# A change to a kernel

A Trainium2 kernel in raw Bass. Each change is traced through the code before it is run; then its result is given, and at the end why.

## The inputs

The reference program's inputs, by name, type and shape:

~~~text
x: float32 [2, 1024, 256]
itok_B_0_63: int32 [2]
itok_B_0_2: int32 [2]
L0_cond_W: float32 [64, 256, 256]
L0_cond_b: float32 [64, 256]
L1_cond_wi: float32 [5, 256, 1024]
L1_cond_wo: float32 [5, 1024, 256]
L1_cond_swi: float32 [2, 256, 1024]
L1_cond_swo: float32 [2, 1024, 256]
L1_cond_g1: float32 [768, 256]
L1_cond_g2: float32 [256, 3]
~~~

## The kernel

This version passes the check below. Parts that the changes do not touch are left out, as marked.

~~~python
from contextlib import ExitStack
import concourse.bass as bass
from concourse import mybir
P = 128
F32 = mybir.dt.float32
F32R = mybir.dt.float32r
I32 = mybir.dt.int32
ALU = mybir.AluOpType
ACT = mybir.ActivationFunctionType
AX = mybir.AxisListType
TOK = 512
DC = 2
# ... lines 13 to 21 stand in the diff
SPLIT = S4 + P
PLAIN = A22 + P
PAIRS = [((0, 0), (0, 1)), ((1, 1), (1, 0)), ((0, 0), (1, 0)), ((1, 1), (0, 1))]
# ... lines 25 to 30 stand in the diff
def build(nc, x_t, cat_w, cat_b, mlp_w, mlp_ids, cat_ids, g1, g2, out_t):
    B, _, _, S = x_t.shape
    D = DC * P
    HALVES = S // TOK
    CATS = cat_w.shape[0]
    BANKS = mlp_w.shape[0]
    EXPERTS = BANKS - SHARED
    assert B == 2 and HALVES == 2
    with ExitStack() as ctx:
        def sb(name, shape, dt=F32, within=ctx):
            return within.enter_context(nc.sbuf_tensor(name, shape, dt))
        def psum(name):
            return ctx.enter_context(nc.psum_tensor(name, [P, TOK], F32))
        def sem(name):
            return ctx.enter_context(nc.semaphore(name))
        x1 = sb("x1", [P, B, HALVES, DC, TOK])
        part_hi = sb("part_hi", [P, len(PARTS), TOK], F32R)
        part_lo = sb("part_lo", [P, len(PARTS), TOK], F32R)
        t_raw = sb("t_raw", [P, 4, TOK])
        t_hi = sb("t_hi", [P, 2, 4, TOK], F32R)
        t_lo = sb("t_lo", [P, 2, 4, TOK], F32R)
        staged = sb("staged", [P, 2, RAW])
        m_hi = sb("m_hi", [P, SLOTS, SPLIT], F32R)
        m_lo = sb("m_lo", [P, SLOTS, SPLIT], F32R)
        kept = sb("kept", [P, 3, TOK])
        g1_sb = sb("g1_sb", [P, 3 * DC, D])
        g2_sb = sb("g2_sb", [P, DC, 3])
        bias = sb("bias", [P, B, DC])
        ones = sb("ones", [P, P])
        gate_part = sb("gate_part", [P, B, D])
        gate_h = sb("gate_h", [P, B * DC])
        logit_half = sb("logit_half", [P, B, 3])
        logit_part = sb("logit_part", [P, B, 3])
        neg_max = sb("neg_max", [P, B])
        exps = sb("exps", [P, B, 3])
# ... lines 66 to 71 stand in the diff
            w_raw = sb("w_raw", [P, B, DC * D], F32, early)
            w_hi = sb("w_hi", [P, B, DC * D], F32R, early)
            w_lo = sb("w_lo", [P, B, DC * D], F32R, early)
        y = sb("y", [P, KEPT, 2, DC * TOK])
        h_hi = sb("h_hi", [P, 2, 4, TOK], F32R)
        h_lo = sb("h_lo", [P, 2, 4, TOK], F32R)
        acc = [[psum(f"acc{s}{d}") for d in range(DC)] for s in range(2)]
        chain = psum("chain")
        left = psum("left")
        right = psum("right")
# ... lines 82 to 90 stand in the diff
        x_first_hi = sem("x_first_hi")
        x_split = [[sem(f"x_split{b}{t}") for t in range(HALVES)] for b in range(B)]
        w_hi_ready = sem("w_hi_ready")
        w_split = [sem(f"w_split{b}") for b in range(B)]
        layer0_done = sem("layer0_done")
        x1_ready = sem("x1_ready")
        part_hi_ready = sem("part_hi_ready")
        part_split = sem("part_split")
        b12_hi_ready = sem("b12_hi_ready")
        b12_split = sem("b12_split")
        t_ready = sem("t_ready")
        t_hi_ready = sem("t_hi_ready")
        t_split = sem("t_split")
        sums_ready = sem("sums_ready")
        m_hi_ready = sem("m_hi_ready")
        m_split = sem("m_split")
        direct_done = sem("direct_done")
        chain_done = sem("chain_done")
        left_done = sem("left_done")
        right_done = sem("right_done")
        kept_ready = sem("kept_ready")
        hidden_ready = sem("hidden_ready")
        h_hi_ready = sem("h_hi_ready")
        h_split = sem("h_split")
        outputs_done = sem("outputs_done")
        y_first = sem("y_first")
        y_second = sem("y_second")
# ... lines 118 to 125 left out
        added = [[sem(f"added{b}{t}") for t in range(HALVES)] for b in range(B)]
        last_added = sem("last_added")
        out_written = sem("out_written")
        def x1_part(b, t, d):
            return x1[:, b, t, d, :]
        def x1_tile(b, t):
            return x1[:, b, t, :, :].rearrange("p d n -> p (d n)")
        def x_part(tensor, b, t, d):
            return tensor[:, b, t, d, :]
        def y_part(q, side, d):
# ... lines 136 to 149 stand in the diff
            return 8 * j + DC * (i + 1)
        def acc_done(q, side, d):
            return 8 * (q * GROUPS + GROUPS - 1) + 4 * side + DC + d + 1
        block = ctx.enter_context(nc.Block())
        @block.sync
# ... lines 155 to 165 stand in the diff
                    bank = bass.ds(mlp, 1)
# ... lines 167 to 176 stand in the diff
            for b in range(B):
                sp.wait_ge(added[b][0], 3)
                sp.dma_start(out_t[b, :, :, 0:TOK], x1[:, b, 0, :, :]).then_inc(out_written, 16)
            for n, (b, t) in enumerate(PAIRS[PASSES[-1][1]]):
                for d in range(DC):
                    sp.wait_ge(last_added, n * DC + d + 1)
                    sp.dma_start(out_t[b, :, d, t * TOK:(t + 1) * TOK], x1_part(b, t, d)).then_inc(out_written, 16)
            sp.wait_ge(out_written, 16 * (B + 2 * DC))
        @block.gpsimd
# ... lines 186 to 211 stand in the diff
                if pair:
                    pool.wait_ge(t_split, 4 * pair)
                subtract(t1, x1_part(c, u, 0), x1_part(b, t, 0)).then_inc(t_ready, 1)
                pool.wait_ge(t_ready, 4 * pair + 1)
                subtract(t2, x1_part(c, u, 1), t1).then_inc(t_ready, 1)
                subtract(t3, x1_part(c, u, 1), x1_part(c, u, 0)).then_inc(t_ready, 1)
                pool.wait_ge(t_ready, 4 * pair + 2)
                subtract(t4, x1_part(b, t, 1), t2).then_inc(t_ready, 1)
            def split_sums(pair):
# ... lines 221 to 237 stand in the diff
                    pool.wait_ge(x1_ready, 8)
                    pair_sums(pair)
                if j in (4, 7, 11):
# ... lines 241 to 257 stand in the diff
                nc.scalar.copy(part_hi[:, n, :], x1_part(b, t, d)).then_inc(part_hi_ready, 1)
            def keep(j, n):
                act.wait_ge(chain_done, before(j, 4) + n + 1)
                if j > DIRECT:
                    act.wait_ge(hidden_ready, before(j, 3))
                nc.scalar.copy(kept[:, n, :], chain[:]).then_inc(kept_ready, 1)
            def hidden_hi(j, i):
# ... lines 265 to 271 stand in the diff
                    act.wait_ge(hidden_ready, before(j, 3) + {0: 1, 2: 2, 3: 3}[i])
                nc.scalar.activation(h_hi[:, j % 2, i, :], hidden[i][:], ACT.Relu).then_inc(h_hi_ready, 1)
            def t_hi_of(pair, i):
                if pair >= 2:
# ... lines 276 to 328 stand in the diff
                for pair, first in ((1, 2), (2, 5), (3, 9)):
                    if j in (first, first + 1):
                        for n in range((j - first) * 2, (j - first) * 2 + 2):
                            t_hi_of(pair, n)
                if j == 4 * GROUPS + 3:
                    act.wait_ge(logits_done, 1)
                    act.wait_ge(neg_max_ready, 1)
                    for b in range(B):
                        nc.scalar.activation(exps[:, b, :], left[:, 8 + b * 3:11 + b * 3], ACT.Exp, bias=neg_max[:, b:b + 1],
                                             accum_out=exp_sum[:, b:b + 1]).then_inc(exps_ready, 1)
        @block.vector
        def _(dve):
            def subtract(out, a, b):
                return nc.vector.tensor_tensor(out, a, b, ALU.subtract)
            def make_x1(b, t, d):
                dve.wait_ge(layer0_done, b * 4 + t * DC + d + 1)
                nc.vector.scalar_tensor_tensor(out=x1_part(b, t, d), in0=acc[t][d][:], scalar=bias[:, b, d:d + 1],
                                               in1=x1_part(b, t, d), op0=ALU.add, op1=ALU.add).then_inc(x1_ready, 1)
            def part_lo_of(n):
# ... lines 348 to 354 stand in the diff
            def add_kept(out, product, n):
                nc.vector.tensor_tensor(out[:], product[:], kept[:, n, :], ALU.add).then_inc(hidden_ready, 1)
            def gate_partial(q):
                kind, pair = PASSES[q]
                for side, (b, t) in enumerate(PAIRS[pair]):
                    if t:
                        continue
                    for d in range(DC):
                        row = g1_sb[:, kind * DC + d, :]
                        first_token = y[:, q, side, d * TOK:d * TOK + 1]
                        if side == 0:
                            dve.wait_ge(y_first, q * DC + d + 1)
                        else:
                            dve.wait_ge(y_second, q * DC + d + 1)
# ... lines 369 to 371 left out
                        else:
                            dve.wait_ge(gate_sums, gate_count[0])
                            nc.vector.scalar_tensor_tensor(out=gate_part[:, b, :], in0=row, scalar=first_token,
                                                           in1=gate_part[:, b, :], op0=ALU.mult, op1=ALU.add
# ... lines 376 to 378 left out
            def gate_logits():
                dve.wait_ge(gate_hidden_done, 1)
                nc.vector.tensor_scalar(gate_h[:], left[:, 0:B * DC], 0.0, None, ALU.max).then_inc(gate_steps, 1)
# ... lines 382 to 385 left out
                for b in range(B):
                    dve.wait_ge(gate_steps, b + 2)
                    nc.vector.scalar_tensor_tensor(out=logit_part[:, b, :], in0=g2_sb[:, 1, :],
                                                   scalar=gate_h[:, b * DC + 1:b * DC + 2], in1=logit_half[:, b, :],
                                                   op0=ALU.mult, op1=ALU.add).then_inc(gate_steps, 1)
            def gate_max():
                dve.wait_ge(logits_done, 1)
                nc.vector.tensor_reduce(neg_max[:], left[:, 8:8 + B * 3].rearrange("p (b k) -> p b k", b=B), AX.X, ALU.max,
# ... lines 394 to 401 left out
            def add_tile(q, side):
                kind, pair = PASSES[q]
                b, t = PAIRS[pair][side]
                if kind and t == 0:
                    dve.wait_ge(added[b][t], kind)
                nc.vector.scalar_tensor_tensor(out=x1_tile(b, t), in0=y[:, q, side, :], scalar=mix[:, b, kind:kind + 1],
                                               in1=x1_tile(b, t), op0=ALU.mult, op1=ALU.add).then_inc(added[b][t], 1)
            def add_acc(q, side, d):
                kind, pair = PASSES[q]
                b, t = PAIRS[pair][side]
                dve.wait_ge(outputs_done, acc_done(q, side, d))
                if kind == 1:
                    dve.wait_ge(added[b][t], 1)
                else:
                    dve.wait_ge(added[b][t], 2 + d)
# ... lines 417 to 434 stand in the diff
            part_lo_of(1)
            make_x1(0, 1, 0)
            make_x1(0, 1, 1)
# ... lines 438 to 479 stand in the diff
                if j % GROUPS == 1 and 0 <= q < KEPT:
                    gate_partial(q)
                if j == KEPT * GROUPS + 2:
                    gate_logits()
                if j == KEPT * GROUPS + 3:
                    gate_max()
                    gate_softmax()
                    add_tile(0, 1)
                    add_tile(1, 0)
                if j == KEPT * GROUPS + 5:
                    add_tile(0, 0)
                    add_tile(1, 1)
                if j == KEPT * GROUPS + 6:
                    add_tile(2, 0)
                    add_tile(2, 1)
                if j == KEPT * GROUPS + 7:
                    add_tile(3, 0)
                    add_tile(3, 1)
            for side in range(2):
                for d in range(DC):
                    add_acc(len(PASSES) - 1, side, d)
        @block.tensor
        def _(pe):
            def three(out, w, at, slot, hi, lo, start, stop):
                for n, (half, moving) in enumerate(((m_hi, hi), (m_hi, lo), (m_lo, hi))):
                    last = nc.tensor.matmul(out[:], half[:, slot, at:at + P], moving, start=(start and n == 0),
# ... lines 506 to 543 stand in the diff
                else:
                    moving = (t_sum(1, 0), part(2))
                three(hidden[i], m_hi, blocks[0], slot, *moving[0], True, False)
                three(hidden[i], m_hi, blocks[1], slot, *moving[1], False, True).then_inc(direct_done, 1)
            def product(j, n):
                q = j // GROUPS
                pair = PASSES[q][1]
                alpha, beta = PAIRS[pair]
# ... lines 552 to 559 stand in the diff
                if n == 2:
                    if j == KEPT * GROUPS + 3:
                        pe.wait_ge(gate_steps, 1)
                    if j == KEPT * GROUPS + 4:
                        pe.wait_ge(neg_max_ready, 1)
                        pe.wait_ge(exps_ready, B)
                    three(left, m_hi, A12, slot, *part(part_no(alpha, 1)), True, True).then_inc(left_done, 1)
# ... lines 567 to 577 stand in the diff
                        pe.wait_ge(t_split, 4 * pair + 3)
                    pe.wait_ge(kept_ready, before(j, 3) + 2)
                    three(chain, m_hi, S3, slot, *t_sum(pair, 2), False, True).then_inc(chain_done, 1)
                if n == 4:
                    if new_pair:
                        pe.wait_ge(t_split, 4 * pair + 4)
                    pe.wait_ge(kept_ready, before(j, 3) + 3)
                    three(chain, m_hi, A22, slot, *t_sum(pair, 3), False, True).then_inc(chain_done, 1)
                if n == 3:
# ... lines 587 to 600 stand in the diff
                    elif q <= KEPT:
                        pe.wait_ge((y_first, y_second)[side], (q - 1) * DC + d + 1)
                    else:
                        b, t = PAIRS[PASSES[q][1]][side]
                        pe.wait_ge(added[b][t], 2 + d)
                last = three(acc[side][d], m_hi, WO + f * D + d * P, j % SLOTS,
                             h_hi[:, j % 2, i, :], h_lo[:, j % 2, i, :], first, final)
                last.then_inc(outputs_done, 1)
# ... lines 609 to 633 stand in the diff
                product(j, 6)
                product(j, 5)
                output(j - 1, 1)
                product(j, 7)
                output(j - 1, 2)
                output(j - 1, 3)
                if j == KEPT * GROUPS + 2:
                    pe.wait_ge(h_split, 4 * j + NTH[0])
                    pe.wait_ge(gate_sums, 12)
                    for b in range(B):
                        for d in range(DC):
                            last = nc.tensor.matmul(left[:, b * DC + d:b * DC + d + 1], gate_part[:, b, d * P:(d + 1) * P],
                                                    ones[:, 0:1], start=True, stop=True)
                    last.then_inc(gate_hidden_done, 1)
                if j == KEPT * GROUPS + 3:
                    pe.wait_ge(h_split, 4 * j + NTH[0])
                    pe.wait_ge(gate_steps, 1 + 2 * B)
                    nc.tensor.matmul(left[:, 8:8 + B * 3], ones[:], logit_part[:].rearrange("p b k -> p (b k)"),
# ... lines 652 to 654 left out
                for u in range(4, 8):
                    output(j - 1, u)
            for u in range(8):
                output(N - 1, u)
def kernel(x, itok_B_0_63, itok_B_0_2, L0_cond_W, L0_cond_b, L1_cond_wi, L1_cond_wo, L1_cond_swi, L1_cond_swo,
           L1_cond_g1, L1_cond_g2):
    import numpy as np
    import concourse.bacc as bacc
    from concourse.bass_utils import run_bass_kernel_spmd
    B, S, D = x.shape
    E, _, F = L1_cond_wi.shape
    K = F // (2 * P)
    def feature_major(a, axis):
        a = np.asarray(a)
        return np.swapaxes(a.reshape(*a.shape[:axis], -1, P, *a.shape[axis + 1:]), axis, axis + 1)
    wi = np.concatenate([np.asarray(L1_cond_wi), np.asarray(L1_cond_swi)])
    wo = np.concatenate([np.asarray(L1_cond_wo), np.asarray(L1_cond_swo)])
# ... lines 672 to 678 stand in the diff
        "cat_b": feature_major(L0_cond_b, 1),
        "mlp_w": mlp_w,
        "mlp_ids": np.asarray(itok_B_0_2)[None],
        "cat_ids": np.asarray(itok_B_0_63)[None],
        "g1": feature_major(L1_cond_g1, 0),
        "g2": feature_major(L1_cond_g2, 0),
    }
    arrays = {name: np.ascontiguousarray(a) for name, a in arrays.items()}
    nc = bacc.Bacc("TRN2", target_bir_lowering=False, num_devices=1)
# ... lines 688 to 693 left out
    return np.ascontiguousarray(got.transpose(0, 3, 2, 1)).reshape(B, S, D)
~~~

## The check

Each version is built for the chip and then run in the instruction-level simulator with its race detector on. The run must end, and the outputs must be finite and agree with the reference within bounds. A version can fail by a data race, a semaphore race, a deadlock, NaN or inf, wrong values, a read of memory that it has not written, or a refusal by the build. The simulator fills memory that was never written with NaN and refuses most reads of bytes that still belong to an earlier tile.

## Change 1, to the kernel above

~~~diff
--- before.py
+++ after.py
@@ -13,9 +13,9 @@
 SHARED = 2
 GROUPS = 4
 DIRECT = 2
-WARMUP = 18
+WARMUP = 16
 SLOTS = 3
-RAW_A21, RAW_WO, RAW_A11, RAW_A12, RAW_A22, RAW_S = 0, 128, 640, 768, 896, 1024
+RAW_A21, RAW_S = 896, 1024
 RAW = RAW_S + 4 * P
 WO, A11, A12, A22, S1, S2, S3, S4 = 0, 512, 640, 768, 896, 1024, 1152, 1280
 A21 = S1
@@ -25,6 +25,7 @@
 PASSES = [(0, 0), (0, 1), (1, 2), (2, 2), (1, 3), (2, 3)]
 KEPT = 4
 N = len(PASSES) * GROUPS
+PAD = 40
 PARTS = [(0, 0, 0), (0, 0, 1), (0, 1, 1), (1, 1, 0), (1, 1, 1), (1, 0, 1)]
 ORDER = [0, 2, 1, 3]
 NTH = [1, 3, 2, 4]
@@ -66,6 +67,8 @@
         exp_sum = sb("exp_sum", [P, B])
         inv_sum = sb("inv_sum", [P, B])
         mix = sb("mix", [P, B, 3])
+        table = sb("table", [P, 1])
+        sb("fill", [P, PAD])
         with ExitStack() as early:
             x_hi = sb("x_hi", [P, B, HALVES, DC, TOK], F32R, early)
             x_lo = sb("x_lo", [P, B, HALVES, DC, TOK], F32R, early)
@@ -82,9 +85,10 @@
         corner = psum("corner")
         hidden = [left, chain, corner, right]
         x_loaded = [[[sem(f"x_loaded{b}{t}{d}") for d in range(DC)] for t in range(HALVES)] for b in range(B)]
-        w_loaded = [sem(f"w_loaded{b}") for b in range(B)]
+        w_loaded = [[sem(f"w_loaded{b}{d}") for d in range(DC)] for b in range(B)]
         bias_loaded = sem("bias_loaded")
         staged_loaded = [sem(f"staged_loaded{i}") for i in range(2)]
+        wo_loaded = [sem(f"wo_loaded{i}") for i in range(DIRECT)]
         g_loaded = sem("g_loaded")
         ones_ready = sem("ones_ready")
         x_hi_ready = [sem(f"x_hi_ready{b}") for b in range(B)]
@@ -136,14 +140,23 @@
             return y[:, q, side, d * TOK:(d + 1) * TOK]
         def part_no(tile, d):
             return PARTS.index((*tile, d))
-        def load_x(eng, b):
-            for t in range(HALVES):
-                for d in range(DC):
-                    eng.dma_start(x1_part(b, t, d), x_t[b][:, d, t * TOK:(t + 1) * TOK]).then_inc(x_loaded[b][t][d], 16)
+        def load_x(eng, b, t):
+            for d in range(DC):
+                eng.dma_start(x1_part(b, t, d), x_t[b][:, d, t * TOK:(t + 1) * TOK]).then_inc(x_loaded[b][t][d], 16)
+        def group_weights(bank, j, columns):
+            return mlp_w[bank, j % GROUPS:j % GROUPS + 1, :, columns].rearrange("a p n -> p (a n)")
         def load_group(eng, bank, j):
-            eng.dma_start(staged[:, j % 2, 0:RAW_S],
-                          mlp_w[bank, j % GROUPS:j % GROUPS + 1].rearrange("a k p n -> p (a k n)")
-                          ).then_inc(staged_loaded[j % 2], 16)
+            if j < DIRECT:
+                eng.dma_start(staged[:, j % 2, A11:RAW_S], group_weights(bank, j, slice(A11, RAW_S))).then_inc(staged_loaded[j % 2], 16)
+                eng.dma_start(staged[:, j % 2, WO:A11], group_weights(bank, j, slice(WO, A11))).then_inc(wo_loaded[j], 16)
+            else:
+                eng.dma_start(staged[:, j % 2, 0:RAW_S], group_weights(bank, j, slice(0, RAW_S))).then_inc(staged_loaded[j % 2], 16)
+        def nth(j, i):
+            return i + 1 if j < DIRECT else NTH[i]
+        def first_part(j):
+            return j + 1 if j < DIRECT else 2 * j + 1
+        def second_part(j):
+            return DIRECT + j + 1 if j < DIRECT else 2 * j + 2
         def before(j, each):
             return (j - DIRECT) * each
         def tile_used(j, i):
@@ -155,11 +168,11 @@
         def _(sp):
             def load_layer0(b):
                 cat = sp.value_load(cat_ids[0:1, b:b + 1], min_val=0, max_val=CATS - 1)
-                sp.dma_start(w_raw[:, b, :], cat_w[bass.ds(cat, 1)].rearrange("a p d n -> p (a d n)")).then_inc(w_loaded[b], 16)
+                for d in range(DC):
+                    sp.dma_start(w_raw[:, b, d * D:(d + 1) * D], cat_w[bass.ds(cat, 1), :, d].rearrange("a p n -> p (a n)")
+                                 ).then_inc(w_loaded[b][d], 16)
                 sp.dma_start(bias[:, b, :], cat_b[bass.ds(cat, 1)].rearrange("a p d -> p (a d)")).then_inc(bias_loaded, 16)
             load_layer0(0)
-            load_x(sp, 1)
-            load_layer0(1)
             for q, (kind, _) in enumerate(PASSES):
                 if kind == 0:
                     mlp = sp.value_load(mlp_ids[0:1, q:q + 1], min_val=0, max_val=EXPERTS - 1)
@@ -167,10 +180,13 @@
                 else:
                     bank = slice(EXPERTS + kind - 1, EXPERTS + kind)
                 for j in range(q * GROUPS, (q + 1) * GROUPS):
-                    if j < 2:
-                        continue
-                    sp.wait_ge(m_split, 2 * (j - 1))
+                    if j >= 2:
+                        sp.wait_ge(m_split, second_part(j - 2))
                     load_group(sp, bank, j)
+                    if j == 1:
+                        for t in range(HALVES):
+                            load_x(sp, 1, t)
+                        load_layer0(1)
                 if q == 0:
                     sp.dma_start(g1_sb[:], g1).then_inc(g_loaded, 16)
                     sp.dma_start(g2_sb[:], g2).then_inc(g_loaded, 16)
@@ -186,26 +202,26 @@
         def _(pool):
             def subtract(out, a, b):
                 return nc.gpsimd.tensor_tensor(out, a, b, ALU.subtract)
+            def split_first(j, second):
+                at, to = (WO, A11) if second else (A11, RAW_S)
+                pool.wait_ge(m_hi_ready, second_part(j) if second else first_part(j))
+                subtract(m_lo[:, j % SLOTS, at:to], staged[:, j % 2, at:to], m_hi[:, j % SLOTS, at:to].bitcast(F32)).then_inc(m_split, 1)
             def split_group(j):
                 raw = staged[:, j % 2, :]
                 pool.wait_ge(staged_loaded[j % 2], 16 * (j // 2 + 1))
-                a21, a11, a12, a22 = (raw[:, at:at + P] for at in (RAW_A21, RAW_A11, RAW_A12, RAW_A22))
+                a11, a12, a22, a21 = (raw[:, at:at + P] for at in (A11, A12, A22, RAW_A21))
                 s1, s2, s3, s4 = (raw[:, RAW_S + i * P:RAW_S + (i + 1) * P] for i in range(4))
-                if j >= DIRECT:
-                    n = before(j, 4)
-                    nc.gpsimd.tensor_tensor(s1, a21, a22, ALU.add).then_inc(sums_ready, 1)
-                    subtract(s3, a11, a21).then_inc(sums_ready, 1)
-                    pool.wait_ge(sums_ready, n + 1)
-                    subtract(s2, s1, a11).then_inc(sums_ready, 1)
-                    pool.wait_ge(sums_ready, n + 3)
-                    subtract(s4, a12, s2).then_inc(sums_ready, 1)
-                pool.wait_ge(m_hi_ready, 2 * j + 1)
-                subtract(m_lo[:, j % SLOTS, 0:PLAIN], raw[:, RAW_WO:RAW_S], m_hi[:, j % SLOTS, 0:PLAIN].bitcast(F32)).then_inc(m_split, 1)
-                pool.wait_ge(m_hi_ready, 2 * j + 2)
-                if j >= DIRECT:
-                    subtract(m_lo[:, j % SLOTS, S1:SPLIT], raw[:, RAW_S:RAW], m_hi[:, j % SLOTS, S1:SPLIT].bitcast(F32)).then_inc(m_split, 1)
-                else:
-                    subtract(m_lo[:, j % SLOTS, A21:A21 + P], a21, m_hi[:, j % SLOTS, A21:A21 + P].bitcast(F32)).then_inc(m_split, 1)
+                n = before(j, 4)
+                nc.gpsimd.tensor_tensor(s1, a21, a22, ALU.add).then_inc(sums_ready, 1)
+                subtract(s3, a11, a21).then_inc(sums_ready, 1)
+                pool.wait_ge(sums_ready, n + 1)
+                subtract(s2, s1, a11).then_inc(sums_ready, 1)
+                pool.wait_ge(sums_ready, n + 3)
+                subtract(s4, a12, s2).then_inc(sums_ready, 1)
+                pool.wait_ge(m_hi_ready, first_part(j))
+                subtract(m_lo[:, j % SLOTS, 0:PLAIN], raw[:, 0:PLAIN], m_hi[:, j % SLOTS, 0:PLAIN].bitcast(F32)).then_inc(m_split, 1)
+                pool.wait_ge(m_hi_ready, second_part(j))
+                subtract(m_lo[:, j % SLOTS, S1:SPLIT], raw[:, RAW_S:RAW], m_hi[:, j % SLOTS, S1:SPLIT].bitcast(F32)).then_inc(m_split, 1)
             def pair_sums(pair):
                 (b, t), (c, u) = PAIRS[pair]
                 t1, t2, t3, t4 = (t_raw[:, i, :] for i in range(4))
@@ -221,17 +237,16 @@
                 for i in range(4):
                     pool.wait_ge(t_hi_ready, 4 * pair + i + 1)
                     subtract(t_lo[:, pair % 2, i, :], t_raw[:, i, :], t_hi[:, pair % 2, i, :].bitcast(F32)).then_inc(t_split, 1)
-            for t in range(HALVES):
-                for d in range(DC):
-                    pool.wait_ge(x_hi_ready[1], t * DC + d + 1)
-                    subtract(x_part(x_lo, 1, t, d), x1_part(1, t, d), x_part(x_hi, 1, t, d).bitcast(F32)).then_inc(x_split[1][t], 1)
-            pool.wait_ge(w_hi_ready, 2)
-            subtract(w_lo[:, 1, :], w_raw[:, 1, :], w_hi[:, 1, :].bitcast(F32)).then_inc(w_split[1], 1)
-            split_group(0)
-            split_group(1)
+            split_first(0, False)
+            split_first(1, False)
+            for d in range(DC):
+                pool.wait_ge(x_hi_ready[1], d + 1)
+                subtract(x_part(x_lo, 1, 0, d), x1_part(1, 0, d), x_part(x_hi, 1, 0, d).bitcast(F32)).then_inc(x_split[1][0], 1)
+            split_first(0, True)
+            split_first(1, True)
             pool.wait_ge(x1_ready, 4)
             pair_sums(0)
-            for j in range(2, N):
+            for j in range(DIRECT, N):
                 split_group(j)
                 if j in (3, 5, 9):
                     pair = (3, 5, 9).index(j) + 1
@@ -241,17 +256,27 @@
                     split_sums((4, 7, 11).index(j) + 1)
         @block.scalar
         def _(act):
+            def split_first_hi(j, second):
+                at, to = (WO, A11) if second else (A11, RAW_S)
+                if second:
+                    act.wait_ge(wo_loaded[j], 16)
+                else:
+                    act.wait_ge(staged_loaded[j % 2], 16)
+                nc.scalar.copy(m_hi[:, j % SLOTS, at:to], staged[:, j % 2, at:to]).then_inc(m_hi_ready, 1)
             def split_hi(j):
                 if j >= SLOTS:
                     act.wait_ge(outputs_done, tile_used(j - SLOTS, 3))
                 act.wait_ge(staged_loaded[j % 2], 16 * (j // 2 + 1))
-                nc.scalar.copy(m_hi[:, j % SLOTS, 0:PLAIN], staged[:, j % 2, RAW_WO:RAW_S]).then_inc(m_hi_ready, 1)
+                nc.scalar.copy(m_hi[:, j % SLOTS, 0:PLAIN], staged[:, j % 2, 0:PLAIN]).then_inc(m_hi_ready, 1)
             def split_hi_sums(j):
-                if j >= DIRECT:
-                    act.wait_ge(sums_ready, before(j + 1, 4))
-                    nc.scalar.copy(m_hi[:, j % SLOTS, S1:SPLIT], staged[:, j % 2, RAW_S:RAW]).then_inc(m_hi_ready, 1)
-                else:
-                    nc.scalar.copy(m_hi[:, j % SLOTS, A21:A21 + P], staged[:, j % 2, RAW_A21:RAW_A21 + P]).then_inc(m_hi_ready, 1)
+                act.wait_ge(sums_ready, before(j + 1, 4))
+                nc.scalar.copy(m_hi[:, j % SLOTS, S1:SPLIT], staged[:, j % 2, RAW_S:RAW]).then_inc(m_hi_ready, 1)
+            def x_hi_of(b, t, d):
+                act.wait_ge(x_loaded[b][t][d], 16)
+                nc.scalar.copy(x_part(x_hi, b, t, d), x1_part(b, t, d)).then_inc(x_hi_ready[b], 1)
+            def w_hi_of(b, d):
+                act.wait_ge(w_loaded[b][d], 16)
+                nc.scalar.copy(w_hi[:, b, d * D:(d + 1) * D], w_raw[:, b, d * D:(d + 1) * D]).then_inc(w_hi_ready, 1)
             def part_hi_of(n):
                 b, t, d = PARTS[n]
                 act.wait_ge(x1_ready, b * 4 + t * DC + d + 1)
@@ -265,7 +290,7 @@
                 if j >= 2:
                     act.wait_ge(outputs_done, tile_used(j - 2, i))
                 if j < DIRECT:
-                    act.wait_ge(direct_done, 4 * j + NTH[i])
+                    act.wait_ge(direct_done, 4 * j + i + 1)
                 elif i == 1:
                     act.wait_ge(chain_done, before(j, 4) + 4)
                 else:
@@ -276,53 +301,56 @@
                     act.wait_ge(right_done, before((pair - 1) * GROUPS, 2))
                 act.wait_ge(t_ready, 4 * pair + i + 1)
                 nc.scalar.copy(t_hi[:, pair % 2, i, :], t_raw[:, i, :]).then_inc(t_hi_ready, 1)
-            load_x(act, 0)
-            mlp = act.value_load(mlp_ids[0:1, 0:1], min_val=0, max_val=EXPERTS - 1)
-            for j in range(2):
-                load_group(act, bass.ds(mlp, 1), j)
-            for d in range(DC):
-                act.wait_ge(x_loaded[0][1][d], 16)
-                nc.scalar.copy(x_part(x_hi, 0, 1, d), x1_part(0, 1, d)).then_inc(x_hi_ready[0], 1)
-            act.wait_ge(w_loaded[0], 16)
-            nc.scalar.copy(w_hi[:, 0, :], w_raw[:, 0, :]).then_inc(w_hi_ready, 1)
-            for t in range(HALVES):
-                for d in range(DC):
-                    act.wait_ge(x_loaded[1][t][d], 16)
-                    nc.scalar.copy(x_part(x_hi, 1, t, d), x1_part(1, t, d)).then_inc(x_hi_ready[1], 1)
-                part_hi_of(t)
-            act.wait_ge(w_loaded[1], 16)
-            nc.scalar.copy(w_hi[:, 1, :], w_raw[:, 1, :]).then_inc(w_hi_ready, 1)
-            split_hi(0)
-            split_hi_sums(0)
+            load_x(act, 0, 0)
+            act.wait_ge(ones_ready, 1)
+            nc.scalar.activation(table[:], ones[:, 0:1], ACT.Relu)
+            load_x(act, 0, 1)
+            for d in range(DC):
+                w_hi_of(0, d)
+            for d in range(DC):
+                x_hi_of(0, 1, d)
+            split_first_hi(0, False)
+            part_hi_of(0)
+            part_hi_of(1)
             act.wait_ge(x1_ready, 3)
             nc.scalar.copy(t_hi[:, 1, 0, :], x1_part(0, 1, 0)).then_inc(b12_hi_ready, 1)
             part_hi_of(2)
-            for j in range(N):
-                if j < DIRECT:
-                    for i in ORDER:
-                        hidden_hi(j, i)
+            split_first_hi(1, False)
+            hidden_hi(0, 0)
+            x_hi_of(1, 0, 0)
+            hidden_hi(0, 1)
+            x_hi_of(1, 0, 1)
+            hidden_hi(0, 2)
+            split_first_hi(0, True)
+            hidden_hi(0, 3)
+            for d in range(DC):
+                w_hi_of(1, d)
+            split_first_hi(1, True)
+            for d in range(DC):
+                x_hi_of(1, 1, d)
+            for i in range(4):
+                hidden_hi(1, i)
+            for n in range(4):
+                t_hi_of(0, n)
+            split_hi(DIRECT)
+            split_hi_sums(DIRECT)
+            for j in range(DIRECT, N):
+                keep(j, 0)
+                if j + 1 < N:
                     split_hi(j + 1)
+                keep(j, 1)
+                hidden_hi(j, 0)
+                if j + 1 < N:
                     split_hi_sums(j + 1)
-                else:
-                    keep(j, 0)
-                    if j + 1 < N:
-                        split_hi(j + 1)
-                    keep(j, 1)
-                    hidden_hi(j, 0)
-                    if j + 1 < N:
-                        split_hi_sums(j + 1)
-                    keep(j, 2)
-                    hidden_hi(j, 2)
-                    hidden_hi(j, 1)
-                    hidden_hi(j, 3)
+                keep(j, 2)
+                hidden_hi(j, 2)
+                hidden_hi(j, 1)
+                hidden_hi(j, 3)
                 q = j // GROUPS - 1
                 if j % GROUPS == 0 and 0 <= q < KEPT:
                     for d in range(DC):
                         act.wait_ge(outputs_done, acc_done(q, 0, d))
                         nc.scalar.copy(y_part(q, 0, d), acc[0][d][:]).then_inc(y_first, 1)
-                if j == 1:
-                    for n in range(4):
-                        t_hi_of(0, n)
                 if j == 2:
                     for n in range(3, 6):
                         part_hi_of(n)
@@ -348,7 +376,7 @@
                 dve.wait_ge(part_hi_ready, n + 1)
                 subtract(part_lo[:, n, :], x1_part(*PARTS[n]), part_hi[:, n, :].bitcast(F32)).then_inc(part_split, 1)
             def hidden_lo(j, i):
-                dve.wait_ge(h_hi_ready, 4 * j + NTH[i])
+                dve.wait_ge(h_hi_ready, 4 * j + nth(j, i))
                 nc.vector.scalar_tensor_tensor(out=h_lo[:, j % 2, i, :], in0=hidden[i][:], scalar=0.0,
                                                in1=h_hi[:, j % 2, i, :].bitcast(F32), op0=ALU.max, op1=ALU.subtract
                                                ).then_inc(h_split, 1)
@@ -417,18 +445,24 @@
                 nc.vector.scalar_tensor_tensor(out=x1_part(b, t, d), in0=acc[side][d][:], scalar=mix[:, b, kind:kind + 1],
                                                in1=x1_part(b, t, d), op0=ALU.mult, op1=ALU.add
                                                ).then_inc(last_added if kind == 2 else added[b][t], 1)
+            def w_lo_of(b, d):
+                dve.wait_ge(w_hi_ready, b * DC + d + 1)
+                at = slice(d * D, (d + 1) * D)
+                subtract(w_lo[:, b, at], w_raw[:, b, at], w_hi[:, b, at].bitcast(F32)).then_inc(w_split[b], 1)
+            def x_lo_of(b, t, d):
+                dve.wait_ge(x_hi_ready[b], b * t * DC + d + 1)
+                subtract(x_part(x_lo, b, t, d), x1_part(b, t, d), x_part(x_hi, b, t, d).bitcast(F32)).then_inc(x_split[b][t], 1)
             nc.vector.memset(ones[:], 1.0).then_inc(ones_ready, 1)
             for d in range(DC):
                 dve.wait_ge(x_loaded[0][0][d], 16)
                 nc.vector.tensor_copy(x_part(x_hi, 0, 0, d), x1_part(0, 0, d)).then_inc(x_first_hi, 1)
                 dve.wait_ge(x_first_hi, d + 1)
                 subtract(x_part(x_lo, 0, 0, d), x1_part(0, 0, d), x_part(x_hi, 0, 0, d).bitcast(F32)).then_inc(x_split[0][0], 1)
-            dve.wait_ge(w_hi_ready, 1)
-            subtract(w_lo[:, 0, :], w_raw[:, 0, :], w_hi[:, 0, :].bitcast(F32)).then_inc(w_split[0], 1)
-            for d in range(DC):
-                dve.wait_ge(x_hi_ready[0], d + 1)
-                subtract(x_part(x_lo, 0, 1, d), x1_part(0, 1, d), x_part(x_hi, 0, 1, d).bitcast(F32)).then_inc(x_split[0][1], 1)
-            dve.wait_ge(bias_loaded, 32)
+            for d in range(DC):
+                w_lo_of(0, d)
+            for d in range(DC):
+                x_lo_of(0, 1, d)
+            dve.wait_ge(bias_loaded, 16)
             make_x1(0, 0, 0)
             make_x1(0, 0, 1)
             part_lo_of(0)
@@ -438,42 +472,47 @@
             dve.wait_ge(b12_hi_ready, 1)
             subtract(t_lo[:, 1, 0, :], x1_part(0, 1, 0), t_hi[:, 1, 0, :].bitcast(F32)).then_inc(b12_split, 1)
             part_lo_of(2)
-            for t in range(HALVES):
-                for d in range(DC):
-                    make_x1(1, t, d)
-            for j in range(N):
+            for i in range(4):
+                hidden_lo(0, i)
+            for d in range(DC):
+                w_lo_of(1, d)
+            for d in range(DC):
+                x_lo_of(1, 1, d)
+            dve.wait_ge(bias_loaded, 32)
+            make_x1(1, 0, 0)
+            for i in range(4):
+                hidden_lo(1, i)
+            make_x1(1, 0, 1)
+            make_x1(1, 1, 0)
+            make_x1(1, 1, 1)
+            for i in range(4):
+                dve.wait_ge(t_hi_ready, i + 1)
+                subtract(t_lo[:, 0, i, :], t_raw[:, i, :], t_hi[:, 0, i, :].bitcast(F32)).then_inc(t_split, 1)
+            for j in range(DIRECT, N):
                 q = (j - 1) // GROUPS - 1
-                if j < DIRECT:
-                    for i in ORDER:
-                        hidden_lo(j, i)
-                else:
-                    dve.wait_ge(left_done, before(j, 1) + 1)
-                    dve.wait_ge(kept_ready, before(j, 3) + 1)
-                    add_kept(left, left, 0)
-                    if j % GROUPS == 1 and q >= 0:
-                        for d in range(DC):
-                            if q < KEPT:
-                                dve.wait_ge(outputs_done, acc_done(q, 1, d))
-                                nc.vector.tensor_copy(y_part(q, 1, d), acc[1][d][:]).then_inc(y_second, 1)
-                            else:
-                                add_acc(q, 1, d)
-                    hidden_lo(j, 0)
-                    dve.wait_ge(right_done, before(j, 2) + 1)
-                    dve.wait_ge(kept_ready, before(j, 3) + 3)
-                    add_kept(corner, right, 2)
-                    hidden_lo(j, 2)
-                    if j == KEPT * GROUPS + GROUPS:
-                        add_acc(KEPT, 0, 0)
-                    dve.wait_ge(right_done, before(j, 2) + 2)
-                    add_kept(right, right, 1)
-                    hidden_lo(j, 1)
-                    if j == KEPT * GROUPS + GROUPS:
-                        add_acc(KEPT, 0, 1)
-                    hidden_lo(j, 3)
-                if j == 1:
-                    for i in range(4):
-                        dve.wait_ge(t_hi_ready, i + 1)
-                        subtract(t_lo[:, 0, i, :], t_raw[:, i, :], t_hi[:, 0, i, :].bitcast(F32)).then_inc(t_split, 1)
+                dve.wait_ge(left_done, before(j, 1) + 1)
+                dve.wait_ge(kept_ready, before(j, 3) + 1)
+                add_kept(left, left, 0)
+                if j % GROUPS == 1 and q >= 0:
+                    for d in range(DC):
+                        if q < KEPT:
+                            dve.wait_ge(outputs_done, acc_done(q, 1, d))
+                            nc.vector.tensor_copy(y_part(q, 1, d), acc[1][d][:]).then_inc(y_second, 1)
+                        else:
+                            add_acc(q, 1, d)
+                hidden_lo(j, 0)
+                dve.wait_ge(right_done, before(j, 2) + 1)
+                dve.wait_ge(kept_ready, before(j, 3) + 3)
+                add_kept(corner, right, 2)
+                hidden_lo(j, 2)
+                if j == KEPT * GROUPS + GROUPS:
+                    add_acc(KEPT, 0, 0)
+                dve.wait_ge(right_done, before(j, 2) + 2)
+                add_kept(right, right, 1)
+                hidden_lo(j, 1)
+                if j == KEPT * GROUPS + GROUPS:
+                    add_acc(KEPT, 0, 1)
+                hidden_lo(j, 3)
                 if j == 2:
                     for n in range(3, 6):
                         part_lo_of(n)
@@ -506,38 +545,35 @@
                                             stop=(stop and n == 2), skip_group_check=True)
                 return last
             def layer0(b, t, d):
-                passes = [(w_hi, x, i) for i in range(DC) for x in (x_hi, x_lo)] + [(w_lo, x_hi, i) for i in range(DC)]
-                for n, (w, x, i) in enumerate(passes):
-                    if t == d == n == 0:
-                        pe.wait_ge(w_hi_ready, b + 1)
-                    if d == 0 and w is w_hi and x is x_hi:
-                        pe.wait_ge(x_split[b][t], i + 1)
-                    if t == d == 0 and n == 2 * DC:
-                        pe.wait_ge(w_split[b], 1)
-                    if b and n == 0:
-                        pe.wait_ge(x1_ready, t * DC + d + 1)
+                for i in range(DC):
                     at = i * D + d * P
-                    last = nc.tensor.matmul(acc[t][d][:], w[:, b, at:at + P], x_part(x, b, t, i),
-                                            start=(n == 0), stop=(n == len(passes) - 1))
+                    for n, (w, x) in enumerate(((w_hi, x_hi), (w_hi, x_lo), (w_lo, x_hi))):
+                        if t == d == n == 0:
+                            pe.wait_ge(w_hi_ready, b * DC + i + 1)
+                        if d == n == 0:
+                            pe.wait_ge(x_split[b][t], i + 1)
+                        if t == d == 0 and n == 2:
+                            pe.wait_ge(w_split[b], i + 1)
+                        if b and i == n == 0:
+                            pe.wait_ge(x1_ready, t * DC + d + 1)
+                        last = nc.tensor.matmul(acc[t][d][:], w[:, b, at:at + P], x_part(x, b, t, i),
+                                                start=(i == n == 0), stop=(i == DC - 1 and n == 2))
                 last.then_inc(layer0_done, 1)
             def part(n):
                 return part_hi[:, n, :], part_lo[:, n, :]
             def t_sum(pair, i):
                 return t_hi[:, pair % 2, i, :], t_lo[:, pair % 2, i, :]
             def direct(j, i):
-                alpha, beta = PAIRS[0]
                 slot = j % SLOTS
                 if i == 0:
-                    pe.wait_ge(m_split, 2 * j + 1)
-                    if j == 0:
-                        pe.wait_ge(part_split, 2)
-                if i == 2:
-                    pe.wait_ge(m_split, 2 * j + 2)
-                    if j == 0:
-                        pe.wait_ge(part_split, 3)
-                        pe.wait_ge(b12_split, 1)
+                    pe.wait_ge(m_split, first_part(j))
+                if j == i == 0:
+                    pe.wait_ge(part_split, 2)
+                if j == 0 and i == 2:
+                    pe.wait_ge(b12_split, 1)
+                    pe.wait_ge(part_split, 3)
                 if j:
-                    pe.wait_ge(h_split, 4 * (j - 1) + NTH[i])
+                    pe.wait_ge(h_split, 4 * (j - 1) + nth(j - 1, i))
                 blocks = (A11, A12) if i in (0, 3) else (A21, A22)
                 if i < 2:
                     moving = (part(0), part(1))
@@ -552,8 +588,8 @@
                 new_pair = j % GROUPS == 0 or j == DIRECT
                 slot = j % SLOTS
                 if n == 1:
-                    pe.wait_ge(m_split, 2 * j + 1)
-                    pe.wait_ge(h_split, 4 * (j - 1) + NTH[1])
+                    pe.wait_ge(m_split, first_part(j))
+                    pe.wait_ge(h_split, 4 * (j - 1) + nth(j - 1, 1))
                     if new_pair:
                         pe.wait_ge(part_split, 1 + max(part_no(alpha, 0), part_no(alpha, 1), part_no(beta, 1)))
                     three(chain, m_hi, A11, slot, *part(part_no(alpha, 0)), True, True).then_inc(chain_done, 1)
@@ -567,11 +603,11 @@
                 if n == 6:
                     if new_pair:
                         pe.wait_ge(t_split, 4 * pair + 2)
-                    pe.wait_ge(m_split, 2 * j + 2)
+                    pe.wait_ge(m_split, second_part(j))
                     pe.wait_ge(kept_ready, before(j, 3) + 1)
                     three(chain, m_hi, S2, slot, *t_sum(pair, 1), False, True).then_inc(chain_done, 1)
                 if n == 5:
-                    pe.wait_ge(h_split, 4 * (j - 1) + NTH[3])
+                    pe.wait_ge(h_split, 4 * (j - 1) + nth(j - 1, 3))
                     three(right, m_hi, S1, slot, *t_sum(pair, 0), True, True).then_inc(right_done, 1)
                 if n == 7:
                     if new_pair:
@@ -587,14 +623,14 @@
                     pe.wait_ge(hidden_ready, before(j, 3) + 2)
                     three(right, m_hi, S4, slot, *part(part_no(beta, 1)), False, True).then_inc(right_done, 1)
             def output(j, u):
-                if j < 0:
-                    return
                 i, d = u // DC, u % DC
                 side, f = i // 2, (0, 1, 1, 0)[i]
                 q = j // GROUPS
                 first, final = j % GROUPS == 0 and i in (0, 2), j % GROUPS == GROUPS - 1 and i in (1, 3)
                 if d == 0:
-                    pe.wait_ge(h_split, 4 * j + NTH[i])
+                    pe.wait_ge(h_split, 4 * j + nth(j, i))
+                if u == 0 and j < DIRECT:
+                    pe.wait_ge(m_split, second_part(j))
                 if first:
                     if q == 0:
                         pe.wait_ge(x1_ready, 4 + side * DC + d + 1)
@@ -609,25 +645,18 @@
             pe.wait_ge(ones_ready, 1)
             for _ in range(WARMUP):
                 nc.tensor.matmul(left[:, 0:P], ones[:], ones[:], start=True, stop=True)
-            for b in range(B):
+            def layer0_of(b):
                 for t in range(HALVES):
                     for d in range(DC):
                         layer0(b, t, d)
-            for j in range(N):
-                if j < DIRECT:
-                    direct(j, 0)
-                    output(j - 1, 0)
-                    direct(j, 2)
-                    output(j - 1, 1)
-                    output(j - 1, 2)
-                    direct(j, 1)
-                    output(j - 1, 3)
-                    output(j - 1, 4)
-                    direct(j, 3)
-                    output(j - 1, 5)
-                    output(j - 1, 6)
-                    output(j - 1, 7)
-                    continue
+            layer0_of(0)
+            for j in range(DIRECT):
+                for i in range(4):
+                    direct(j, i)
+            layer0_of(1)
+            for u in range(8):
+                output(0, u)
+            for j in range(DIRECT, N):
                 product(j, 1)
                 product(j, 2)
                 output(j - 1, 0)
@@ -672,7 +701,7 @@
     n = len(wi)
     wi = wi.reshape(n, DC, P, K, 2, P).transpose(0, 3, 4, 1, 2, 5)
     wo = wo.reshape(n, K, 2, P, D).transpose(0, 1, 3, 2, 4).reshape(n, K, P, 2 * D)
-    mlp_w = np.concatenate([wi[:, :, 1, 0], wo, wi[:, :, 0, 0], wi[:, :, 0, 1], wi[:, :, 1, 1]], axis=-1)
+    mlp_w = np.concatenate([wo, wi[:, :, 0, 0], wi[:, :, 0, 1], wi[:, :, 1, 1], wi[:, :, 1, 0]], axis=-1)
     arrays = {
         "x_t": np.asarray(x).reshape(B, S, DC, P).transpose(0, 3, 2, 1),
         "cat_w": feature_major(L0_cond_W, 1),
~~~

### Trace

1. The hunks, in diff order:
   - Constants: `WARMUP` becomes 16, the raw weight layout becomes WO/A11/A12/A22/A21, and `PAD` = 40 is added.
   - Allocation: `table` and `fill` are added before the `early` stack.
   - Semaphores: `w_loaded` is split per d, and `wo_loaded` is added.
   - Helpers: `load_x` handles one half, `load_group` is split for j < 2, and `nth`, `first_part` and `second_part` are added.
   - Sync: groups 0 and 1 are loaded first, then x of batch 1, then `load_layer0(1)`.
   - Pool: `split_first` is added, with only two x_lo pieces left here.
   - Scalar: the prologue is reordered, so hidden_hi(0,·) comes before `w_hi_of(1,·)`.
   - Vector: w_lo and x_lo pieces are added, bias waits become 16 and then 32, and the prologue is reordered.
   - Tensor: layer0 loops i outermost; batch 0, direct 0 and 1, batch 1, then `output(0, u)`.
   - Host: `mlp_w` is concatenated in the new order.

2. Weight layout. The host gives wo at 0..512, then wi(0,0), wi(0,1), wi(1,1) and wi(1,0) at 512, 640, 768 and 896. These match WO, A11, A12, A22 and `RAW_A21` = 896 = `A21` = S1. `PLAIN` is 768+128 = 896, so the first S1 column is not touched by the plain copy. For j < 2, A11:RAW_S (512..1024) and WO:A11 (0..512) cover everything read. The layout agrees.

3. m counters. Scalar issues `split_first_hi` in the order (0,F), (1,F), (0,T), (1,T), giving `m_hi_ready` 1, 2, 3, 4. `first_part(0)`=1, `first_part(1)`=2, `second_part(0)`=DIRECT+1=3, `second_part(1)`=4. Group 2 has 2·2+1=5 and 6, and group 23 has 47 and 48. Pool increments `m_split` in the same order. Sync at j=2 waits for 3 and at j=3 for 4, which are the last reads of the staged slots 0 and 1. These counts hold.

4. x counters. `x_hi_ready[1]` runs (0,0)=1, (0,1)=2, (1,0)=3, (1,1)=4. `x_lo_of(1,1,d)` waits b·t·DC+d+1 = 3, 4, and `x_lo_of(0,1,d)` waits 1, 2. `w_hi_ready` is 1, 2 for batch 0 and 3, 4 for batch 1, equal to b·DC+d+1. These match too.

5. Is there a cycle in the reordered prologue? direct(0,i) needs batch-0 parts, `b12_split` and `m_split` 1, all issued earlier on Scalar, Vector and Pool. direct(1,i) waits `h_split` i+1, from `hidden_lo(0,i)`, which precedes every batch-1 step on Vector. Scalar's `x_hi_of(1,0,0)` needs a DMA that Sync issues before its first `m_split` wait. layer0(1,0,0) needs `x_split[1][0]` from Pool, which waits only on Scalar. `hidden_hi(1,i)` needs direct_done 4+i+1, which precedes batch 1 on Tensor. `make_x1(1,0,0)` waits `layer0_done` 5 and then `hidden_lo(1,i)` follows; neither needs the other. `t_hi_of(0,n)` needs `x1_ready` 4 through Pool. No cycle appears.

6. `nc.scalar.activation(table[:], ones[:, 0:1], ACT.Relu)` reads `ones` after `ones_ready` 1 and writes an otherwise unread [P,1] buffer. It is legal and harmless.

7. SBUF bytes per partition, outside the shared tail. x1 16384, parts 24576, t_raw 8192, t_hi and t_lo 32768, staged 12288, m_hi and m_lo 33792, kept 6144 and g1_sb 6144 give 140288. The small tensors, with `table` 4 and `fill` 160, add 2900, giving 143188. The tail y 32768 + h_hi 16384 + h_lo 16384 = 65536 brings 208724 or so. The Trainium skill's SBUF page gives about 208 KiB (212992) usable, leaving about 4.2 KB. It fits only because the 45056 bytes of `early` are reused; without reuse the sum would be about 253780.

8. What overlays what? From the tail's base, x_hi is 0..16384, x_lo ..32768, w_raw 32768..36864, w_hi ..40960, w_lo ..45056. After `early` closes, y takes 0..32768, h_hi 32768..49152 and h_lo the rest. Each `h_hi[:, s, i, :]` is 2048 bytes, and each batch of w_raw, w_hi or w_lo is 512·4 = 2048 bytes. So h_hi(0,0)=w_raw[0], (0,1)=w_raw[1], (0,2)=w_hi[0], (0,3)=w_hi[1], (1,0)=w_lo[0] and (1,1)=w_lo[1].

9. Does a wait keep these lifetimes apart? Previously all layer0 work for both batches preceded the first hidden_hi. Now Scalar runs `hidden_hi(0, 1)`, writing w_raw[1]'s bytes, while Sync's `load_layer0(1)` DMA writes `w_raw[:, 1, ...]`. The only wait on that DMA is `act.wait_ge(w_loaded[b][d], 16)` inside `w_hi_of(1, d)`, later on Scalar than `hidden_hi(0, 3)`. The earlier `x_hi_of(1, 0, 0)` waits on a different DMA. Nothing orders the two writes: a data race.

10. Further clashes follow. `w_hi_of(1, d)` writes w_hi[1], the bytes of h_hi(0,3), while Vector's `hidden_lo(0, 3)` reads them; no wait on h_split stands before it. Tensor's `output(0, 6)` reads h_hi(0,3) after batch 1, so those values are gone. `hidden_hi(1, 1)` writes w_lo[1], which layer0(1) on Tensor still reads. Even a lucky order gives wrong numbers.

11. Bias. `dve.wait_ge(bias_loaded, 16)` now stands while both bias DMAs add 16 to the one semaphore, and Sync issues the second with no wait on the first. The Trainium skill's DMA page says a DMA's 16 is made of separate increments and that two DMAs in flight on one semaphore can fill each other's count. So 16 does not prove bias[0] landed: a semaphore race is possible too. The old wait for 32 avoided it.

12. Layer0 accumulation on Tensor: `start` holds only at i=n=0 and `stop` at i=1, n=2, in separate acc banks. `x1_ready` t·DC+d+1 guards the reuse for batch 1. No fault there.

13. Two faults remain. The overlay of h_hi on batch-1 layer-0 weights is in the addresses and unordered on every schedule. The forecast is a data race on w_raw[1]/h_hi(0,1) or its neighbours, with a semaphore race on `bias_loaded` as the chief alternative.

Verdict before the run: it fails with a data race (chance of passing: 5 in 100).

### Result

The version was refused by the build.

~~~text
ValueError: Input dims and shape must have the same length. input_dims = [["a"], ["p"], ["n"]], input_shape = [1, 1, 128, 512]
  line 167, in build: @block.sync
  line 185, in _: load_group(sp, bank, j)
  line 150, in load_group: eng.dma_start(staged[:, j % 2, A11:RAW_S], group_weights(bank, j, slice(A11, RAW_S))).then_inc(staged_loaded[j % 2], 16)
  line 147, in group_weights: return mlp_w[bank, j % GROUPS:j % GROUPS + 1, :, columns].rearrange("a p n -> p (a n)")
~~~

## Trying a fix

The message says that a pattern naming three dims, `a`, `p` and `n`, meets an operand of shape [1, 1, 128, 512]. In `group_weights`, `bank` selects one bank by a range, `j % GROUPS:j % GROUPS + 1` is also a range, and `:` and `columns` keep the partition and column dims, so four dims remain. The 512 is `RAW_S - A11`, 1024 - 512, from the first load of group 0. The removed line had four names, `a k p n`; the new helper dropped `k` while keeping the group range. The pattern has to name that dim and fold it, of size 1, into the free side. Mending the helper serves all three loads in `load_group`. The `cat_w` pattern keeps three names because its integer `d` removes a dim, so it has no such slip.

~~~diff
--- before.py
+++ after.py
@@ -145,5 +145,5 @@
                 eng.dma_start(x1_part(b, t, d), x_t[b][:, d, t * TOK:(t + 1) * TOK]).then_inc(x_loaded[b][t][d], 16)
         def group_weights(bank, j, columns):
-            return mlp_w[bank, j % GROUPS:j % GROUPS + 1, :, columns].rearrange("a p n -> p (a n)")
+            return mlp_w[bank, j % GROUPS:j % GROUPS + 1, :, columns].rearrange("a k p n -> p (a k n)")
         def load_group(eng, bank, j):
             if j < DIRECT:
~~~

Four names now meet four dims, and the result is [128, columns], the shape of each `staged` slice, so this refusal goes away. The patch moves no count and no address. It therefore leaves the faults of steps 9 to 11 exposed: `h_hi` of group 0 over `w_raw` and `w_hi` of batch 1 with no wait between, and the wait for 16 on `bias_loaded`. A race report is much the likelier outcome. Chance of passing: 4 in 100.

The patched version failed with a semaphore race.

~~~text
SemaphoreRace: SP (I-140) increments semaphore 112:bias_loaded from 16 to 32 and is not ordered after DVE (I-1262)'s wait for it >= 16, which can be met by SP (I-77) (incremented it to 16) and also by this update: on hardware the wait may pass after either.
~~~

### A second try, on top of the first

The refusal is gone, and a fault it hid shows, the one of step 11. Both `load_layer0` calls add 16 to `bias_loaded`. The first brings it to 16, the second from 16 to 32; Vector's `dve.wait_ge(bias_loaded, 16)` can be met by parts of either, and SP issues the second transfer without waiting for Vector. The change lowered this wait from 32. Waiting for 32 would close a circle: SP issues the second bias load after group 1, but keeping the early start needs batch 0 alone, so each batch gets its own semaphore. Steps 8 to 10 hold another fault: `h_hi` of group 0 lies on batch-1 weights. Those 3 * 2048 = 6144 bytes equal `kept`, first written after `layer0_of(1)`. Placing batch-1 weights under `kept`, and batch-0 weights under `h_hi`, separates the lifetimes without more space.

~~~diff
--- before.py
+++ after.py
@@ -54,5 +54,4 @@
         m_hi = sb("m_hi", [P, SLOTS, SPLIT], F32R)
         m_lo = sb("m_lo", [P, SLOTS, SPLIT], F32R)
-        kept = sb("kept", [P, 3, TOK])
         g1_sb = sb("g1_sb", [P, 3 * DC, D])
         g2_sb = sb("g2_sb", [P, DC, 3])
@@ -73,8 +72,11 @@
             x_hi = sb("x_hi", [P, B, HALVES, DC, TOK], F32R, early)
             x_lo = sb("x_lo", [P, B, HALVES, DC, TOK], F32R, early)
-            w_raw = sb("w_raw", [P, B, DC * D], F32, early)
-            w_hi = sb("w_hi", [P, B, DC * D], F32R, early)
-            w_lo = sb("w_lo", [P, B, DC * D], F32R, early)
+            w_raw, w_hi, w_lo = {}, {}, {}
+            for b in (1, 0):
+                w_raw[b] = sb(f"w_raw{b}", [P, DC * D], F32, early)
+                w_hi[b] = sb(f"w_hi{b}", [P, DC * D], F32R, early)
+                w_lo[b] = sb(f"w_lo{b}", [P, DC * D], F32R, early)
         y = sb("y", [P, KEPT, 2, DC * TOK])
+        kept = sb("kept", [P, 3, TOK])
         h_hi = sb("h_hi", [P, 2, 4, TOK], F32R)
         h_lo = sb("h_lo", [P, 2, 4, TOK], F32R)
@@ -87,5 +89,5 @@
         x_loaded = [[[sem(f"x_loaded{b}{t}{d}") for d in range(DC)] for t in range(HALVES)] for b in range(B)]
         w_loaded = [[sem(f"w_loaded{b}{d}") for d in range(DC)] for b in range(B)]
-        bias_loaded = sem("bias_loaded")
+        bias_loaded = [sem(f"bias_loaded{b}") for b in range(B)]
         staged_loaded = [sem(f"staged_loaded{i}") for i in range(2)]
         wo_loaded = [sem(f"wo_loaded{i}") for i in range(DIRECT)]
@@ -170,7 +172,7 @@
                 cat = sp.value_load(cat_ids[0:1, b:b + 1], min_val=0, max_val=CATS - 1)
                 for d in range(DC):
-                    sp.dma_start(w_raw[:, b, d * D:(d + 1) * D], cat_w[bass.ds(cat, 1), :, d].rearrange("a p n -> p (a n)")
+                    sp.dma_start(w_raw[b][:, d * D:(d + 1) * D], cat_w[bass.ds(cat, 1), :, d].rearrange("a p n -> p (a n)")
                                  ).then_inc(w_loaded[b][d], 16)
-                sp.dma_start(bias[:, b, :], cat_b[bass.ds(cat, 1)].rearrange("a p d -> p (a d)")).then_inc(bias_loaded, 16)
+                sp.dma_start(bias[:, b, :], cat_b[bass.ds(cat, 1)].rearrange("a p d -> p (a d)")).then_inc(bias_loaded[b], 16)
             load_layer0(0)
             for q, (kind, _) in enumerate(PASSES):
@@ -277,5 +279,5 @@
             def w_hi_of(b, d):
                 act.wait_ge(w_loaded[b][d], 16)
-                nc.scalar.copy(w_hi[:, b, d * D:(d + 1) * D], w_raw[:, b, d * D:(d + 1) * D]).then_inc(w_hi_ready, 1)
+                nc.scalar.copy(w_hi[b][:, d * D:(d + 1) * D], w_raw[b][:, d * D:(d + 1) * D]).then_inc(w_hi_ready, 1)
             def part_hi_of(n):
                 b, t, d = PARTS[n]
@@ -449,5 +451,5 @@
                 dve.wait_ge(w_hi_ready, b * DC + d + 1)
                 at = slice(d * D, (d + 1) * D)
-                subtract(w_lo[:, b, at], w_raw[:, b, at], w_hi[:, b, at].bitcast(F32)).then_inc(w_split[b], 1)
+                subtract(w_lo[b][:, at], w_raw[b][:, at], w_hi[b][:, at].bitcast(F32)).then_inc(w_split[b], 1)
             def x_lo_of(b, t, d):
                 dve.wait_ge(x_hi_ready[b], b * t * DC + d + 1)
@@ -463,5 +465,5 @@
             for d in range(DC):
                 x_lo_of(0, 1, d)
-            dve.wait_ge(bias_loaded, 16)
+            dve.wait_ge(bias_loaded[0], 16)
             make_x1(0, 0, 0)
             make_x1(0, 0, 1)
@@ -479,5 +481,5 @@
             for d in range(DC):
                 x_lo_of(1, 1, d)
-            dve.wait_ge(bias_loaded, 32)
+            dve.wait_ge(bias_loaded[1], 16)
             make_x1(1, 0, 0)
             for i in range(4):
@@ -557,5 +559,5 @@
                         if b and i == n == 0:
                             pe.wait_ge(x1_ready, t * DC + d + 1)
-                        last = nc.tensor.matmul(acc[t][d][:], w[:, b, at:at + P], x_part(x, b, t, i),
+                        last = nc.tensor.matmul(acc[t][d][:], w[b][:, at:at + P], x_part(x, b, t, i),
                                                 start=(i == n == 0), stop=(i == DC - 1 and n == 2))
                 last.then_inc(layer0_done, 1)
~~~

Each bias wait now counts one transfer. `keep(2, 0)` waits for a `chain_done` that follows `layer0_of(1)`, and `hidden_hi(0, i)` waits for a `direct_done` that follows `layer0_of(0)`, so each overlay is ordered. The space total stays the same and one semaphore is added. The overlay rests on the allocator reusing addresses in order after `early` closes, with `y` exactly covering `x_hi` and `x_lo`. A further hidden race in the reordered prologue is the main risk. Chance of passing: 77 in 100.

The patched version passed the check.

The patched version passed, on the checker only and not on a chip. The two patched runs bear out the cures: with the four-name pattern the build went through, and with a bias semaphore for each batch the semaphore race was no longer reported. "Waiting for 32 would close a circle" is false: SP meets no `m_split` wait before the second bias load, so 32 would only hold batch 0 longer. No run reported the `h_hi` overlay or tested the moved buffers alone; no overlap is given up.

## Why change 1 failed

The rule of the refusal comes from the message: the left side of a `rearrange` pattern needs one entry, a name or a bracketed group of names, for each dimension of the operand. The removed line of `load_group` kept it with `"a k p n -> p (a k n)"` on the same two leading indices.

The run after that repair bore out step 11. An increment that a wait did not count is safe when it is ordered after the wait or after the increments that the wait counted; here it was ordered after neither. Before the change the wait took the full total of both bias loads, so no increment was left uncounted.

The overlay of steps 8 to 10 needs an ordering between the last use of the early weights and the first write of `h_hi`. Before the change all layer-0 work preceded the first `hidden_hi`. No run named this clash.

On a chip. The build refuses this version, so no program exists and nothing reaches a chip.

The trace in hindsight. Step 2 closed the weight layout on column offsets alone and never visited the `rearrange` call in the new `group_weights`. It assumed the view was legal. The removed line of `load_group` shows four dimensions; so does the host, whose `mlp_w` is bank, group, partition, column. Counting names against dimensions would have shown the refusal before any run.

The shared `bias_loaded` of step 11 was real: it was the report of the second run, once the build went through. The race of steps 8 to 10 follows from the printed lines, but no run reported it, and the patched version moved the buffers in the same try as the bias repair. Step 13 is false in counting only two faults, since the pattern was a third, and it ranked the data race first, where the build stopped first and the semaphore race came next. The byte sums in step 7 recount correctly.

To carry over. When a change moves an indexed DRAM view into a helper and rewrites its `rearrange` pattern, count the dimensions left after indexing (a one-long slice keeps its dimension, an integer drops it) against the entries on the left side of the pattern (a bracketed group counts as one), before tracing any races. Where a wait must tell one transfer from another, give each its own semaphore, or order the other's increment after the wait or after the increments that the wait counts.
